# A change to a kernel

A Trainium2 kernel in Tile. Each change is traced through the code before it is run; then its result is given, and at the end why.

## The inputs

From the reference program:

~~~python
kernel_name = 'mk_conv_preact_d2_conv_nchw768_32eb48'
~~~

The reference program's inputs, by name, type and shape:

~~~text
x: float32 [2, 768, 64, 64]
L0_conv_in_proj_w: float32 [1536, 768]
L0_conv_conv_w: float32 [1536, 1, 3, 3]
L0_conv_conv_b: float32 [1536]
L0_conv_x_proj_w: float32 [56, 1536]
L0_conv_dt_w: float32 [1, 1536, 48]
L0_conv_dt_b: float32 [1, 1536]
L0_conv_A_log: float32 [1, 1536, 4]
L0_conv_D_param: float32 [1, 1536]
L0_conv_ln_g: float32 [1536]
L0_conv_ln_b: float32 [1536]
L0_conv_out_proj_w: float32 [768, 1536]
L1_conv_W_qkv: float32 [768, 768]
L1_conv_W_out: float32 [768, 768]
L1_conv_temp: float32 [12, 1]
~~~

## The kernel

This version passes the check below. Parts that the changes do not touch are left out, as marked.

~~~python
from contextlib import ExitStack
import concourse.bass as bass
import concourse.tile as tile
from concourse import mybir
from concourse._compat import with_exitstack
F32 = mybir.dt.float32
AF = mybir.ActivationFunctionType
ALU = mybir.AluOpType
AX = mybir.AxisListType
PSUM = bass.MemoryType.PSUM
DRAM = bass.MemoryType.DRAM
P = 128
NB, DM, H, W = 2, 768, 64, 64
L = H * W
DI = 2 * DM
R = DM // 16
NS = 4
RX = R + 2 * NS
KM = DM // P
KI = DI // P
G = 32
GC = DM // G
HEADS = 12
HD = DM // HEADS
EPS = 1e-5
TR = 8
TL = TR * W
NT = H // TR
NI = NB * NT
NQ0 = NI * KI
QL = 512
NQ = L // QL
NB4 = QL // P
PC_W, PC_A, PC_D, PC_CB, PC_DB, PC_G, PC_B, PC_N = 0, 9, 13, 14, 15, 16, 17, 18
EXPLN_SET = "natural_log_exp_and_others"
SILU_SET = "silu_and_others"
SOFTPLUS_SET = "softplus"
DMA_TAPS = ((0, 2, 6), (0, 2, 6), (0, 2, 6), (0, 2))
PE_TAPS = ((), (), (1,), (1, 7))
FILL_TAPS = (1,)
AHEAD = 15
BEHIND = 12
N_SLOT = AHEAD + BEHIND + 9 + 9 + 1
N_WEIGHT = 4
N_MORE = 29
N_TAIL = BEHIND + 3 + AHEAD + 2
XD2 = 64
XM = XD2 + R
# ... lines 49 to 52 left out
):
    ident, ones, eps_c = consts
    wp = ctx.enter_context(tc.tile_pool(name="l0w", bufs=1))
    right = ExitStack()
    r0 = right.enter_context(tc.tile_pool(name="l0r", bufs=1, side="right"))
    pc = wp.tile([P, KI, PC_N], F32, name="pc")
    nc.sync.dma_start(pc, pc_in)
    comb = wp.tile([P, 2, P], F32, name="comb")
    nc.sync.dma_start(comb, comb_in)
    xsum = r0.tile([P, XM], F32, name="xsum")
    nc.sync.dma_start(xsum, xsum_in)
    pick = wp.tile([2, P + 1], F32, name="pick")
    nc.sync.dma_start(pick, pick_in)
    xp_w = r0.tile([P, KI, XD2], F32, name="xp_w")
    dt_w = r0.tile([XM, KI // 2, P], F32, name="dt_w")
    neg_a = r0.tile([P, KI, NS], F32, name="neg_a")
    bias_o = wp.tile([P, KM], F32, name="bias_o")
    xscale = [wp.tile([P, KM], F32, name=f"xscale{b}") for b in range(NB)]
    xbias = [wp.tile([P, KM], F32, name=f"xbias{b}") for b in range(NB)]
    xv = [x[b].rearrange("(k p) h w -> p k (h w)", p=P) for b in range(NB)]
    gp = ctx.enter_context(tc.tile_pool(name="l0gn", bufs=1))
    st_in = [gp.tile([P, KM, L // 512, 6], F32, name="st_in")] * NB
    mv_in = [gp.tile([P, KM, 2], F32, name=f"mv_in{b}") for b in range(NB)]
    xs_bufs = [r0.tile([P, TR + 2, W + 2], F32, name=f"xs{j}") for j in range(2)]
    carry = [r0.tile([P, 2, W], F32, name=f"carry{c}") for c in range(KI)]
    state = [r0.tile([P, NS], F32, name=f"state{c}") for c in range(KI)]
    zeros = r0.tile([P, W + 2], F32, name="zeros")
# ... lines 80 to 84 left out
    xd = r0.tile([XM, TL], F32, name="xd")
    rs = wp.tile([P, TL], F32, name="rs")
    slots = [wp.tile([P, TL], F32, name=f"u{j}") for j in range(N_SLOT)]
    def take():
        return slots.pop(0)
    give = slots.append
    wst = [wp.tile([P, KM * P], F32, name=f"w{j}") for j in range(N_WEIGHT)]
    def take_w(chunks):
        return wst.pop(0).rearrange("p (k m) -> p k m", k=chunks)
    def give_w(w):
        wst.append(w.rearrange("p k m -> p (k m)"))
    wk = ctx.enter_context(tc.tile_pool(name="l0wk", bufs=2))
    psA = ctx.enter_context(tc.tile_pool(name="l0_psa", bufs=1, space=PSUM))
    psC = ctx.enter_context(tc.tile_pool(name="l0_psc", bufs=1, space=PSUM))
    psZ = ctx.enter_context(tc.tile_pool(name="l0_psz", bufs=1, space=PSUM))
    psX = ctx.enter_context(tc.tile_pool(name="l0_psx", bufs=1, space=PSUM))
    psO = ctx.enter_context(tc.tile_pool(name="l0_pso", bufs=1, space=PSUM))
    psS = ctx.enter_context(tc.tile_pool(name="l0_pss", bufs=1, space=PSUM))
    acc = psC.tile([P, 512], F32, tag="acc", name="acc_mark")
    nc.tensor.matmul(acc, ident, xs_bufs[0][:, :TR, :W], start=True, stop=True)
    pieces = {}
    def gn_load(b, v):
        k, h = divmod(v, L // 512)
        if b == 0:
            pieces[b, v] = take()
        else:
            tag, bufs = (("delta", 3), ("sq", 3), ("du", 2))[v % 8 // 3]
            pieces[b, v] = wk.tile([P, 512], F32, tag=tag, name=f"xg{b}_{v}", bufs=bufs)
        nc.sync.dma_start(pieces[b, v], xv[b][:, k, h * 512 : (h + 1) * 512])
    def gn_piece(b, v):
        k, h = divmod(v, L // 512)
        piece = pieces.pop((b, v))
        nc.vector.bn_stats(st_in[b][:, k, h, :], piece)
        if b == 0:
            give(piece)
    def gn_parts(name, mv, mean, rstd, then):
        st = {"held": []}
        def load(what):
            if what in st:
                return
            if what == "avg":
                st["held"] = [take()]
                st["avg"] = st["held"][0][:, : KM * G].rearrange("p (k g) -> p k g", g=G)
                nc.sync.dma_start(st["avg"], gavg_in)
            else:
                st["held"] = [take(), take()]
                st["sel"] = []
                for h, t in enumerate(st["held"]):
                    t = t[:G, : KM // 2 * P].rearrange("g (k p) -> g k p", p=P)
                    nc.sync.dma_start(t, gsel_in[:, h * (KM // 2) : (h + 1) * (KM // 2), :])
                    st["sel"] += [t[:, k, :] for k in range(KM // 2)]
        def done(what):
            st.pop(what)
            for t in st["held"]:
                give(t)
        def average(src):
            st["ps"] = psZ.tile([P, 512], F32, tag="pz", name=f"pg_{name}")
            for k in range(KM):
                nc.tensor.matmul(st["ps"][:G, 0:1], st["avg"][:, k, :], src[:, k : k + 1], start=(k == 0), stop=(k == KM - 1))
            done("avg")
        def groups():
            st["gs"] = gp.tile([G, 1], F32, tag="gn_g", name=f"gs_{name}")
            nc.vector.tensor_copy(st["gs"], st["ps"][:G, 0:1])
        def spread_groups():
            st["ps"] = psZ.tile([P, 512], F32, tag="pz", name=f"pb_{name}")
            for k in range(KM):
                nc.tensor.matmul(st["ps"][:, k : k + 1], st["sel"][k], st["gs"], start=True, stop=True)
            done("sel")
        d = gp.tile([P, KM], F32, tag="gn_d", name=f"d_{name}")
        def deviations():
            nc.vector.tensor_copy(mean, st["ps"][:, :KM])
            nc.vector.tensor_sub(d, mv[:, :, 0], mean)
            nc.vector.tensor_mul(d, d, d)
            nc.vector.tensor_add(d, d, mv[:, :, 1])
        def variance():
            nc.vector.tensor_scalar_add(d, st["ps"][:, :KM], EPS)
            nc.scalar.activation(d, d, AF.Sqrt)
        def end():
            nc.vector.reciprocal(rstd, d)
            then()
        nothing = lambda: None
        return [
            (lambda: load("avg"), lambda: average(mv[:, :, 0]), groups),
            (lambda: load("sel"), spread_groups, deviations),
            (lambda: load("avg"), lambda: average(d), groups),
            (lambda: load("sel"), spread_groups, variance),
            (nothing, nothing, end),
        ]
    def gn_finish(b):
        for k in range(KM):
            nc.vector.bn_aggr(mv_in[b][:, k, :], st_in[b][:, k, :, :])
        mean = gp.tile([P, KM], F32, name=f"xmean{b}")
        def then():
            nc.vector.tensor_mul(xbias[b], mean, xscale[b])
            nc.vector.tensor_scalar_mul(xbias[b], xbias[b], -1.0)
            nc.vector.tensor_scalar_mul(stats1[b][:, :, 2 * NT], mv_in[b][:, :, 0], -1.0)
        return gn_parts(f"x{b}", mv_in[b], mean, xscale[b], then)
    HM = DM // 2
    def out_weights_load(sp):
        wg = sp.tile([P, KI, DM], F32, name="wg")
        for k in range(0, KI, 3):
            nc.sync.dma_start(wg[:, k : k + 3, :], out_wT[k * P : (k + 3) * P, :].rearrange("(k p) m -> p k m", p=P))
        return wg
    def out_weights(sp, wg):
        gb = psO.tile([P, 2, 512], F32, tag="po", name="pgb")
        for e in range(2):
            for k in range(KI):
                nc.tensor.matmul(
                    gb[:2, e, :HM], pc[:, k, PC_G : PC_B + 1], wg[:, k, e * HM : (e + 1) * HM], start=(k == 0), stop=(k == KI - 1)
                )
        rows = sp.tile([2, 2, HM], F32, name="gb_rows")
        nc.scalar.copy(rows, gb[:2, :, :HM])
        rv = rows.rearrange("r e m -> r (e m)")
        pb = psS.tile([P, 512], F32, tag="st", name="pbo")
        for m in range(KM):
            nc.tensor.matmul(pb[:, m : m + 1], rv[:, m * P : (m + 1) * P], pick[:, P : P + 1], start=True, stop=True)
        nc.scalar.copy(bias_o, pb[:, :KM])
        wm = psO.tile([P, 2, 512], F32, tag="po", name="pwm")
        for e in range(2):
            nc.tensor.matmul(wm[:, e, :HM], pick[:, :P], rows[:, e, :], start=True, stop=True)
        wmean = sp.tile([P, 2, HM], F32, name="wmean")
        nc.scalar.copy(wmean, wm[:, :, :HM])
        for k in range(KI):
            nc.gpsimd.tensor_scalar_mul(wg[:, k, :], wg[:, k, :], pc[:, k, PC_G : PC_G + 1])
            nc.gpsimd.tensor_sub(wg[:, k, :], wg[:, k, :], wmean.rearrange("p e m -> p (e m)"))
    def out_weights_store(wg, k):
        nc.sync.dma_start(
            wo_dr[:, k // 3, :, k % 3, :].rearrange("q p m -> p q m"), wg[:, k, :].rearrange("p (q m) -> p q m", m=2 * P)
        )
    us, deltas, dus, sqs, tms = {}, {}, {}, {}, {}
    xts, x0s, wis, wos, pas, accs, dgs, pxs, pzs, sts, pos, xrs = {}, {}, {}, {}, {}, {}, {}, {}, {}, {}, {}, {}
    def where(n):
        i, c = divmod(n, KI)
        return i, c, i // NT, i % NT
    def load_x(i, k):
        b, t = divmod(i, NT)
        xt = take()
        n = min(TL, L - W - t * TL)
        nc.sync.dma_start(xt[:, :n], xv[b][:, k, W + t * TL : W + t * TL + n])
        if n < TL and b + 1 < NB:
            nc.sync.dma_start(xt[:, n:], xv[b + 1][:, k, : TL - n])
        xts[i, k] = xt
    def norm_x(i, k):
        b, t = divmod(i, NT)
        n = min(TL, L - W - t * TL)
        for bb, c in ((b, slice(0, n)), (b + 1, slice(n, TL))):
            if bb < NB and c.start < TL:
                nc.scalar.activation(
                    xts[i, k][:, c], xts[i, k][:, c], AF.Identity, bias=xbias[bb][:, k : k + 1], scale=xscale[bb][:, k : k + 1]
                )
    def load_wi(n):
        w = take_w(KM)
        nc.sync.dma_start(w, in_wP[n % KI])
        wis[n] = w
    def load_wo(g):
        r = g % KI
        w = take_w(3)
        nc.sync.dma_start(w, wo_dr[r // 4, r % 4])
        wos[g] = w
    def row0(n):
        if n == 0:
            x0s["tile"] = take()
            x0s[0] = x0s["tile"][:, : KM * W].rearrange("p (k w) -> p k w", w=W)
            nc.sync.dma_start(x0s[0], xv[0][:, :, :W])
            for k in range(KM):
                nc.scalar.activation(
                    x0s[0][:, k, :], x0s[0][:, k, :], AF.Identity, bias=xbias[0][:, k : k + 1], scale=xscale[0][:, k : k + 1]
                )
        p0 = psZ.tile([P, 512], F32, tag="pz", name=f"pa0_{n}")
        for k in range(KM):
            nc.tensor.matmul(p0[:, :W], wis[n][:, k, :], x0s[0][:, k, :], start=(k == 0), stop=(k == KM - 1))
        nc.scalar.copy(carry[n][:, 1, :], p0[:, :W])
        if n == KI - 1:
            give(x0s.pop("tile"))
    def in_proj(n):
        i, c, b, t = where(n)
        nn = TL if t < NT - 1 or b + 1 < NB else TL - W
        w = wis.pop(n)
        pa = psA.tile([P, 512], F32, tag="psa", name=f"pa{n}")
        for k in range(KM):
            nc.tensor.matmul(pa[:, :nn], w[:, k, :], xts[i, k][:, :nn], start=(k == 0), stop=(k == KM - 1))
        pas[n] = pa
        give_w(w)
        if c == KI - 1:
            for k in range(KM):
                give(xts.pop((i, k)))
    def in_proj_evict(n):
# ... lines 272 to 279 left out
        else:
            nc.scalar.copy(xs[:, TR + 1, :], zeros)
            if b + 1 < NB:
                nc.scalar.copy(carry[c][:, 0, :], zeros[:, :W])
                nc.scalar.copy(carry[c][:, 1, :], pa[:, (TR - 1) * W :])
    def dma_taps(a):
        return DMA_TAPS[a % 4] if a >= AHEAD else ()
    def pe_taps(a):
        return PE_TAPS[a % 4] if a >= AHEAD else FILL_TAPS
    def diag(a):
        c = a % KI
        dg = wk.tile([P, 2, P], F32, tag="dg", name=f"dg{a}")
        for q, j in enumerate(pe_taps(a)):
            nc.scalar.activation(dg[:, q, :], ident, AF.Copy, scale=pc[:, c, PC_W + j : PC_W + j + 1])
        dgs[a] = dg
    def tap_act(a):
        acc = psC.tile([P, 512], F32, tag="acc", name=f"acc{a}")
        nc.scalar.activation(
            acc.rearrange("p (h w) -> p h w", w=W), xs_bufs[a % 2][:, 1 : 1 + TR, 1 : 1 + W], AF.Copy,
            scale=pc[:, a % KI, PC_W + 4 : PC_W + 5],
        )
        accs[a] = acc
    def taps_act(a):
        xs, c = xs_bufs[a % 2], a % KI
        tms[a] = (tm_bufs[a % 2], tm_bufs[2], tm_bufs[3 + a % 2])
        for tm, j in zip(tms[a], dma_taps(a)):
            dy, dx = divmod(j, 3)
            nc.scalar.activation(
                tm.rearrange("p (h w) -> p h w", w=W), xs[:, dy : dy + TR, dx : dx + W], AF.Copy,
                scale=pc[:, c, PC_W + j : PC_W + j + 1],
            )
    def taps_dma_sum(a, q):
        nc.gpsimd.dma_start(tms[a][0], tms[a][q], accum_op=ALU.add)
    def taps_dma(a):
        nc.gpsimd.dma_start(us[a], tms.pop(a)[0], accum_op=ALU.add)
    def taps_pe(a):
        xs, dg = xs_bufs[a % 2], dgs.pop(a)
        for q, j in enumerate(pe_taps(a)):
            dy, dx = divmod(j, 3)
            nc.tensor.matmul(
                accs[a], dg[:, q, :], xs[:, dy : dy + TR, dx : dx + W], start=False, stop=(j == pe_taps(a)[-1]),
                skip_group_check=True,
            )
    def taps_dve(a):
        c = a % KI
        taps = [j for j in range(9) if j != 4 and j not in pe_taps(a) + dma_taps(a)]
        xs, acc = xs_bufs[a % 2], accs.pop(a).rearrange("p (h w) -> p h w", w=W)
        u = take()
        us[a] = u
        for j in taps:
            dy, dx = divmod(j, 3)
            dst = u.rearrange("p (h w) -> p h w", w=W) if j == taps[-1] else acc
            nc.vector.scalar_tensor_tensor(
                dst, xs[:, dy : dy + TR, dx : dx + W], pc[:, c, PC_W + j : PC_W + j + 1], acc, ALU.mult, ALU.add
            )
    def silu(a):
        nc.scalar.activation(us[a], us[a], AF.Silu, bias=pc[:, a % KI, PC_CB : PC_CB + 1])
    def x_proj_pair(a):
        i, c, b, t = where(a)
        if c == 0:
            pxs[i] = psX.tile([P, 512], F32, tag="px", name=f"px{i}")
        for e in range(2):
            nc.tensor.matmul(
                pxs[i][e * XD2 : (e + 1) * XD2, :], xp_w[:, c + e, :], us[a + e], start=(c == 0), stop=(c == KI - 2)
            )
    def x_halves(i):
        xe = take()
        nc.scalar.copy(xe, pxs.pop(i))
        pxs["halves"] = xe
    def x_sum(i):
        px = psX.tile([P, 512], F32, tag="px", name=f"pxs{i}")
        nc.tensor.matmul(px[:XM, :], xsum, pxs["halves"], start=True, stop=True)
        give(pxs.pop("halves"))
        pxs["sum"] = px
    def x_dbl(i):
        nc.scalar.copy(xd, pxs.pop("sum")[:XM, :])
        nc.sync.dma_start(bc_dr[i], xd[R : R + 2 * NS, :])
    def load_bc(i, h):
        nc.sync.dma_start(bc[:, h * NS : (h + 1) * NS, :], bc_dr[i][h * NS : (h + 1) * NS, :].partition_broadcast(P))
    def dt_pair(g):
        pz = psZ.tile([P, 2, 512], F32, tag="pz", name=f"pz{g}")
        for e in range(2):
            r = slice(e * XD2, e * XD2 + R)
            nc.tensor.matmul(pz[:, e, :], dt_w[r, (g % KI) // 2, :], xd[r, :], start=True, stop=True)
        pzs[g] = pz
    def softplus_pair(g):
        pz = pzs.pop(g)
        for e in range(2):
            deltas[g + e] = wk.tile([P, TL], F32, tag="delta", name=f"dl{g + e}", bufs=3)
            nc.scalar.activation(deltas[g + e], pz[:, e, :], AF.Softplus, bias=pc[:, (g + e) % KI, PC_DB : PC_DB + 1])
    def exps(g):
        c = g % KI
        for n in range(NS):
            nc.scalar.activation(das[g % 2][:, n, 1:], deltas[g], AF.Exp, scale=neg_a[:, c, n : n + 1])
    def du(g):
        dus[g] = wk.tile([P, TL], F32, tag="du", name=f"du{g}")
        nc.gpsimd.tensor_mul(dus[g], deltas.pop(g), us[g])
    def ysums(g, n):
        return ysum[:, n * (1 + g % 2), :]
    def sum1(g):
        da = das[g % 2]
        nc.gpsimd.tensor_add(ysum[:, 0 : 2 + g % 2 : 1 + g % 2, :], da[:, 0:2, 1:], da[:, 2:4, 1:])
    def d_times_u(g):
        nc.scalar.activation(us[g], us[g], AF.Copy, scale=pc[:, g % KI, PC_D : PC_D + 1])
    def y_dma(g, n):
        nc.gpsimd.dma_start(us[g], ysums(g, n), accum_op=ALU.add)
    def scan(g):
        i, c, b, t = where(g)
        nc.vector.tensor_mul(s[:, :, 1:], dus.pop(g).unsqueeze(1).to_broadcast([P, NS, TL]), bc[:, :NS, :])
        sf = s.rearrange("p n l -> p (n l)")
        nc.vector.tensor_tensor_scan(sf, das[g % 2].rearrange("p n l -> p (n l)"), sf, 0.0, ALU.mult, ALU.add)
    def state_in(g):
        i, c, b, t = where(g)
        nc.scalar.copy(s[:, :, 0], state[c] if t else zeros[:, :NS])
    def times_c(g):
        nc.vector.tensor_mul(das[g % 2][:, :, 1:], s[:, :, 1:], bc[:, NS:, :])
    def state_out(g):
        i, c, b, t = where(g)
        if t < NT - 1:
            nc.scalar.copy(state[c], s[:, :, TL])
    def square(g):
        sqs[g] = wk.tile([P, TL], F32, tag="sq", name=f"sq{g}", bufs=3)
        nc.scalar.activation(sqs[g], us[g], AF.Square)
    def sums_pair(g):
        i, c, b, t = where(g)
        if c == 0:
            sts[i] = psS.tile([P, 512], F32, tag="st", name=f"st{i}")
        st = sts[i]
        for j in range(4):
            e = j % 2
            src = us[g + e] if j < 2 else sqs.pop(g + e)
            nc.tensor.matmul(st[32 * j : 32 * (j + 1), :], ones[:, :32], src, start=(c == 0), stop=(c == KI - 2))
    def norm_sums(i):
        pt = wk.tile([P, TL], F32, tag="sq", name=f"pt{i}", bufs=3)
        nc.scalar.copy(pt, sts.pop(i))
        sqs["pt"] = pt
    def norm_rs(i):
        pt = sqs.pop("pt")
        pm = psZ.tile([P, 2, 512], F32, tag="pz", name=f"pm{i}")
        for e in range(2):
            nc.tensor.matmul(pm[:, e, :], comb[:, e, :], pt, start=True, stop=True)
        mu2 = wk.tile([P, TL], F32, tag="sq", name=f"mu2_{i}", bufs=3)
        nc.scalar.activation(mu2, pm[:, 0, :], AF.Square)
        return pm, mu2
    def norm_rs2(i, pm, mu2):
        nc.vector.scalar_tensor_tensor(mu2, mu2, -1.0, pm[:, 1, :], ALU.mult, ALU.add)
        nc.vector.tensor_scalar_max(mu2, mu2, 0.0)
        nc.scalar.activation(rs, mu2, AF.Ln, bias=eps_c)
        nc.scalar.activation(rs, rs, AF.Exp, scale=-0.5)
    def load_xr(g):
        i, r = (g - BEHIND) // KI, g % KI
        b, t = divmod(i, NT)
        for e in range(2):
            m = 2 * (r // 4) + e
            xr = take()
            nc.sync.dma_start(xr, xv[b][:, m, t * TL : (t + 1) * TL])
            xrs[i, m] = xr
    def out_proj(g):
# ... lines 438 to 440 left out
        if r % 4 == 0:
            pos[0] = psO.tile([P, 2, 512], F32, tag="po", name=f"po{g}")
        po = pos[0]
# ... lines 444 to 451 left out
    def out_evict(g):
        po = pos[0]
        i, r = (g - 1 - BEHIND) // KI, (g - 1) % KI
        b, t = divmod(i, NT)
        for e in range(2):
            m = 2 * (r // 4) + e
            xr = xrs[i, m]
            nc.vector.tensor_mul(po[:, e, :], po[:, e, :], rs)
            nc.vector.scalar_tensor_tensor(xr, po[:, e, :], bias_o[:, m : m + 1], xr, ALU.add, ALU.add)
            nc.sync.dma_start(x1[b][m * P : (m + 1) * P, t * TL : (t + 1) * TL], xr)
    def out_sums(g):
        i, r = (g - 3 - BEHIND) // KI, (g - 3) % KI
        b, t = divmod(i, NT)
        for e in range(2):
            m = 2 * (r // 4) + e
            xr = xrs.pop((i, m))
            junk = take()
            give(junk)
            for q, f in enumerate((AF.Identity, AF.Square)):
                nc.scalar.activation(
                    junk, xr, f, bias=stats1[b][:, m, 2 * NT : 2 * NT + 1], accum_out=stats1[b][:, m, q * NT + t : q * NT + t + 1]
                )
            give(xr)
    scale1 = [gp.tile([P, KM], F32, name=f"scale1_{b}") for b in range(NB)]
    bias1 = [gp.tile([P, KM], F32, name=f"bias1_{b}") for b in range(NB)]
    ss = [gp.tile([P, KM, NQ], F32, name=f"ss{b}") for b in range(NB)]
    x1s, w1s, pis, pits, ats, dots, phs = {}, {}, {}, {}, {}, {}, {}
    def gn_next(b):
        mv = gp.tile([P, KM, 2], F32, name=f"mv1_{b}")
        for q in range(2):
            nc.vector.tensor_reduce(mv[:, :, q], stats1[b][:, :, q * NT : (q + 1) * NT], AX.X, ALU.add)
        nc.vector.tensor_scalar_mul(mv, mv, 1.0 / L)
        sq = gp.tile([P, KM], F32, name=f"msq{b}")
        nc.vector.tensor_mul(sq, mv[:, :, 0], mv[:, :, 0])
        nc.vector.tensor_sub(mv[:, :, 1], mv[:, :, 1], sq)
        nc.vector.tensor_scalar_max(mv[:, :, 1], mv[:, :, 1], 0.0)
        nc.vector.tensor_sub(mv[:, :, 0], mv[:, :, 0], stats1[b][:, :, 2 * NT])
        mean = gp.tile([P, KM], F32, name=f"mean1_{b}")
        def then():
            nc.vector.tensor_mul(bias1[b], mean, scale1[b])
            nc.vector.tensor_scalar_mul(bias1[b], bias1[b], -1.0)
        return gn_parts(f"y{b}", mv, mean, scale1[b], then)
    def load_x1(b, j, k):
        x1s[b, j, k] = take()
        nc.sync.dma_start(x1s[b, j, k], x1[b][k * P : (k + 1) * P, j * QL : (j + 1) * QL])
    def norm_x1(b, j, k):
        nc.scalar.activation(
            x1s[b, j, k], x1s[b, j, k], AF.Identity, bias=bias1[b][:, k : k + 1], scale=scale1[b][:, k : k + 1]
        )
    def load_w1(src):
        w = take_w(KM)
        nc.sync.dma_start(w, src)
        return w
    def p1_mm(d, w, pa, ks):
        b, j, m = d
        for k in ks:
            nc.tensor.matmul(pa, w[:, k, :], x1s[b, j, k], start=(k == 0), stop=(k == KM - 1))
        if ks[-1] == KM - 1:
            give_w(w)
        if m == KM - 1 and ks[-1] == KM - 1:
            for k in range(KM):
                give(x1s.pop((b, j, k)))
    def p1_evict(d, pa):
        b, j, m = d
        w = take()
        nc.scalar.copy(w, pa)
        nc.scalar.activation(pa, pa, AF.Square, accum_out=ss[b][:, m, j : j + 1])
        w1s[b, m, j] = w
    def p3_load(d):
        b, j, m = d
        xr = take()
        nc.sync.dma_start(xr, x1[b][m * P : (m + 1) * P, j * QL : (j + 1) * QL])
        return load_w1(woutP[m]), xr
    def p3_scale(d, w):
        nc.gpsimd.tensor_mul(w, w, ats[d[0]].unsqueeze(2).to_broadcast([P, KM, P]))
    def p3_mm(d, w, po, ks):
        b, j, m = d
        for k in ks:
            nc.tensor.matmul(po, w[:, k, :], w1s[b, k, j], start=(k == 0), stop=(k == KM - 1))
        if ks[-1] == KM - 1:
            give_w(w)
        if m == KM - 1 and ks[-1] == KM - 1:
            for k in range(KM):
                give(w1s.pop((b, k, j)))
    def p3_evict(d, po, xr):
        b, j, m = d
        nc.vector.tensor_add(xr, po, xr)
        nc.sync.dma_start(out[b][m * P : (m + 1) * P, j * QL : (j + 1) * QL], xr)
        give(xr)
# ... lines 541 to 549 left out
    def next_x1(d):
        at = TILES1.index(d[:2]) + 1
        return [TILES1[at] + (k,) for k in range(d[2] + 1)] if at < len(TILES1) else []
    def half_a():
# ... lines 554 to 567 left out
        bank, tag = ((psA, "psa"), (psC, "acc"))[p % 2]
        cur["ps"] = bank.tile([P, 512], F32, tag=tag, name=f"mm{p}")
        (p1_mm if kind == "p1" else p3_mm)(d, ready[p][0], cur["ps"], range(3))
    def half_b():
        p = cur["p"]
        kind, d = order[p]
        (p1_mm if kind == "p1" else p3_mm)(d, ready[p][0], cur["ps"], range(3, KM))
        if kind == "p1":
            p1_evict(d, cur["ps"])
            for t in cur["new"]:
                norm_x1(*t)
        else:
            p3_evict(d, cur["ps"], ready[p][1])
        ready[p] = None
        cur["p"] += 1
    def product(n=1):
        for _ in range(n):
            half_a()
            half_b()
    def squares(b, j):
        for m in range(KM):
            w2 = take()
            nc.scalar.activation(w2, w1s[b, m, j], AF.Square)
            sqs[b, j, m] = w2
    def head_weights(b):
        nrm = gp.tile([P, KM], F32, name=f"nrm{b}")
        nc.vector.tensor_reduce(nrm, ss[b], AX.X, ALU.add)
        nc.vector.tensor_scalar_max(nrm, nrm, 1e-24)
        nc.vector.reciprocal(nrm, nrm)
        nc.vector.tensor_mul(nrm, nrm, temp)
        nc.vector.tensor_mul(gcol, hcol, nrm.unsqueeze(2).to_broadcast([P, KM, 32]))
    def head_rows(b, j):
        pr = psX.tile([P, 512], F32, tag="px", name=f"pr{b}_{j}")
        for m in range(KM):
            w2 = sqs.pop((b, j, m))
            r = 32 * (m % 4)
            nc.tensor.matmul(pr[r : r + 32, :], gcol[:, m, :], w2, start=(m < 4), stop=(m in (2, 3, 4, 5)))
            give(w2)
        lt = wk.tile([P, QL], F32, tag="du", name=f"lt{b}_{j}", bufs=2)
        nc.scalar.copy(lt, pr)
        pits["lt"] = lt
    def head_columns(b, j):
        pl = psX.tile([P, 512], F32, tag="px", name=f"pl{b}_{j}")
        plv = pl[:, : NB4 * HEADS].rearrange("p (q h) -> p q h", h=HEADS)
        lt = pits.pop("lt")
        for q in range(NB4):
            nc.tensor.matmul(plv[:, q, :], lt[:, q * P : (q + 1) * P], hsel, start=True, stop=True)
        pis["l"] = plv
    def softmax_a(b, j):
        plv = pis.pop("l")
        mx = small.tile([P, NB4], F32, tag="mx", name=f"mx{b}_{j}")
        nc.vector.tensor_reduce(mx, plv, AX.X, ALU.max)
        e = small.tile([P, NB4, HEADS], F32, tag="e", name=f"e{b}_{j}")
        nc.vector.tensor_sub(e, plv, mx.unsqueeze(2).to_broadcast([P, NB4, HEADS]))
        nc.scalar.activation(e, e, AF.Exp)
        pis["e"] = e
    def softmax_b(b, j):
        e = pis.pop("e")
        sm = small.tile([P, NB4], F32, tag="sm", name=f"sm{b}_{j}")
# ... lines 627 to 632 left out
        pt = psS.tile([P, 512], F32, tag="st", name=f"pt{b}_{j}")
# ... lines 634 to 637 left out
        pit = wk.tile([P, QL], F32, tag="delta", name=f"pit{b}_{j}", bufs=3)
        nc.scalar.copy(pit, pt)
        pits[b, j] = pit
    def spread(b, j, ms):
        for m in ms:
            if m in (0, 4):
                pits["z"] = psZ.tile([P, 2, 512], F32, tag="pz", name=f"ppz{b}_{j}_{m}")
            if m == 2:
                pits["o"] = psO.tile([P, 2, 512], F32, tag="po", name=f"ppo{b}_{j}")
            pb = pits["o" if m in (2, 3) else "z"][:, m % 2, :]
            r = 32 * (m % 4)
            nc.tensor.matmul(pb, esel[r : r + HEADS, m, :], pits[b, j][r : r + HEADS, :], start=True, stop=True)
            pits[b, j, m] = pb
    def times_pi(b, j, ms):
        for m in ms:
            w, v = w1s[b, m, j], take()
            nc.vector.tensor_mul(v, pits.pop((b, j, m)), w)
            w1s[b, m, j] = v
            pis[b, j, m] = w
    def pi_sums(b, j, ms):
        for m in ms:
            w = pis.pop((b, j, m))
            nc.vector.tensor_tensor_reduce(w, w1s[b, m, j], w, 1.0, 0.0, ALU.mult, ALU.add, dots[b][:, m, j : j + 1])
            give(w)
    def attention(b, lead, more):
        dots[b] = gp1.tile([P, KM, NQ], F32, name=f"dots{b}")
        phs[b] = gp1.tile([P, NQ, HEADS], F32, name=f"ph{b}")
# ... lines 665 to 692 left out
        ph = gp1.tile([P, HEADS], F32, name=f"phs{b}")
        nc.vector.tensor_reduce(ph, phs[b].rearrange("p j h -> p h j"), AX.X, ALU.add)
        product()
        pp = psS.tile([P, 512], F32, tag="st", name=f"pp{b}")
        nc.tensor.matmul(pp[:, :HEADS], ones, ph, start=True, stop=True)
        ppv = pp[:, :HEADS].rearrange("p (m e) -> p m e", e=2)
        rp = gp1.tile([P, KM], F32, name=f"rp{b}")
# ... lines 700 to 703 left out
        at = gp1.tile([P, KM], F32, name=f"at{b}")
# ... lines 705 to 707 left out
        nc.vector.reciprocal(at, at)
        nc.vector.tensor_scalar_mul(at, at, -1.0)
        ats[b] = at
        product(more)
    norms = {}
    N_PIECE = KM * (L // 512)
    PER_STEP = 3
    with tc.manual_schedule():
        for v in range(N_PIECE):
            gn_load(0, v)
            gn_piece(0, v)
        for k in range(KM):
            load_x(0, k)
        load_wi(0)
        nc.sync.dma_start(xp_w, xp_wP)
        nc.sync.dma_start(dt_w, dt_wP)
        for load, pe, dve in gn_finish(0):
            load()
            pe()
            dve()
        for k in range(KM):
            norm_x(0, k)
        nc.scalar.activation(neg_a, pc[:, :, PC_A : PC_A + NS], AF.Exp)
        nc.scalar.mul(neg_a, neg_a, -1.0)
        def step(g, prep=None):
            a, n = g + AHEAD, g + AHEAD + 2
            v = n
            do_b, do_c = 0 <= g < NQ0, BEHIND <= g < NQ0 + BEHIND
            if n + 1 < NQ0:
                load_wi(n + 1)
            elif NQ0 <= n + 1 < NQ0 + N_TAIL:
                wis[n + 1] = load_w1(qkvP[(n + 1) % KM])
            if BEHIND <= g + 1 < NQ0 + BEHIND:
                load_wo(g + 1)
            if do_c and g % 4 == 3:
                load_xr(g)
            if n < KI:
                row0(n)
            for q in range(v * PER_STEP, min((v + 1) * PER_STEP, N_PIECE)):
                gn_load(1, q)
            xd_now = g % KI == KI - 2 and 0 <= g // KI + 1 < NI
            if xd_now:
                x_halves(g // KI + 1)
# ... lines 751 to 754 left out
            elif n < NQ0 + N_TAIL:
                pas[n] = psA.tile([P, 512], F32, tag="psa", name=f"pq{n}")
# ... lines 757 to 763 left out
            if 0 <= a < NQ0:
                taps_dve(a)
            if BEHIND < g <= NQ0 + BEHIND and (g - BEHIND) % 4 == 0:
                out_evict(g)
            for q in range((v - 1) * PER_STEP, min(v * PER_STEP, N_PIECE)):
                if q >= 0:
                    gn_piece(1, q)
            if BEHIND + 2 < g and (g - BEHIND) % 4 == 2:
                out_sums(g)
            if 0 <= a + 1 < NQ0:
# ... lines 774 to 802 left out
            elif n < NQ0 + N_TAIL:
                d = P1[n - NQ0][1]
                p1_evict(d, pas.pop(n))
                for k in {2: [0], 3: [1], 4: [2], 5: [3, 4, 5]}.get(d[2], []):
                    load_x1(0, d[1] + 1, k)
                for k in {3: [0], 4: [1], 5: [2, 3, 4, 5]}.get(d[2], []):
                    norm_x1(0, d[1] + 1, k)
            if AHEAD <= a + 1 < NQ0:
                taps_act(a + 1)
            if 0 <= g - 3 < NQ0:
                square(g - 3)
            rs_now = g % KI == 3 and BEHIND < g < NQ0 + BEHIND
            if rs_now:
                norm_sums(g // KI - 1)
# ... lines 817 to 820 left out
            late_tap = AHEAD <= a < NQ0 and len(dma_taps(a)) > 2
            if late_tap:
                taps_dma_sum(a, 2)
            if 0 <= g - 1 < NQ0:
# ... lines 825 to 827 left out
            if AHEAD <= a < NQ0 and not late_tap:
                taps_dma(a)
            if AHEAD <= a + 1 < NQ0:
                taps_dma_sum(a + 1, 1)
            if late_tap:
                taps_dma(a)
            if do_b:
# ... lines 835 to 861 left out
            if prep:
                prep()
            if do_silu:
                for q in range(0, 4, 2):
                    x_proj_pair(a - 4 + q)
            if (v - 1) * PER_STEP == N_PIECE:
                norms[g + 2] = gn_finish(1)
            if g == NQ0 // NB + 2 * KI:
                norms[g + 2] = gn_next(0)
# ... lines 871 to 874 left out
        with tc.tile_pool(name="l0st", bufs=1, side="right") as sp:
            wg = out_weights_load(sp)
            for g in range(-AHEAD - 2, -1):
                step(g, (lambda: out_weights(sp, wg)) if g == -AHEAD + 5 else None)
                if g >= -AHEAD + 7:
                    for k in ((g + AHEAD - 7) * 2, (g + AHEAD - 7) * 2 + 1):
                        if k < KI:
                            out_weights_store(wg, k)
        late = right.enter_context(tc.tile_pool(name="l0l", bufs=1, side="right"))
        bc = late.tile([P, 2 * NS, TL], F32, name="bc")
        ysum = late.tile([P, 3, TL], F32, name="ysum")
        tm_bufs = [late.tile([P, TL], F32, name=f"tm{j}") for j in range(5)]
        das = [late.tile([P, NS, TL + 1], F32, name=f"da{j}") for j in range(2)]
        for da in das:
            nc.gpsimd.memset(da[:, :, 0], 0.0)
        s = late.tile([P, NS, TL + 1], F32, name="s")
# ... lines 891 to 893 left out
        gp1 = ctx.enter_context(tc.tile_pool(name="l1c", bufs=1, side="right"))
        small = ctx.enter_context(tc.tile_pool(name="l1k", bufs=2, side="right"))
        slots += [gp1.tile([P, TL], F32, name=f"v{j}") for j in range(N_MORE)]
        temp = gp1.tile([P, KM], F32, name="temp")
        nc.sync.dma_start(temp, temp_c)
        hcol = gp1.tile([P, KM, 32], F32, name="hcol")
        nc.sync.dma_start(hcol, hcol_in)
        gcol = gp1.tile([P, KM, 32], F32, name="gcol")
        hsel = gp1.tile([P, HEADS], F32, name="hsel")
        nc.sync.dma_start(hsel, hsel_in)
        esel = gp1.tile([P, KM, P], F32, name="esel")
        nc.sync.dma_start(esel, esel_in)
        pi4 = [gp1.tile([P, NB4, 4, 32], F32, name=f"pi4_{j}") for j in range(2)]
# ... lines 907 to 910 left out
        for load, pe, dve in gn_next(1):
# ... lines 912 to 923 left out
):
    nc = tc.nc
    keep = ctx.enter_context(tc.tile_pool(name="keep", bufs=1))
    dram = ctx.enter_context(tc.tile_pool(name="dram", bufs=1, space=DRAM))
    x1 = [dram.tile([DM, L], F32, name=f"x1_{b}") for b in range(NB)]
    stats1 = [keep.tile([P, KM, 2 * NT + 1], F32, name=f"stats1_{b}") for b in range(NB)]
    ident = keep.tile([P, P], F32, name="ident")
    nc.sync.dma_start(ident, ident_in)
    ones = keep.tile([P, P], F32, name="ones")
    nc.vector.memset(ones, 1.0)
    eps_c = keep.tile([P, 1], F32, name="eps_c")
    nc.vector.memset(eps_c, EPS)
    consts = (ident, ones, eps_c)
    wo_dr = dram.tile([KM // 2, KI // 3, P, 3, 2 * P], F32, name="wo_dr")
    bc_dr = [dram.tile([2 * NS, TL], F32, name=f"bc_dr{i}") for i in range(NI)]
# ... lines 939 to 942 left out
def kernel(**inputs):
# ... lines 944 to 946 left out
    a = {k: np.asarray(v) for k, v in inputs.items()}
    def rows(v, n):
        return v.reshape(KI, P, n).transpose(1, 0, 2)
    p0 = "L0_conv_"
    pc = np.concatenate(
        [
            rows(a[p0 + "conv_w"], 9),
            rows(a[p0 + "A_log"], NS),
            rows(a[p0 + "D_param"], 1),
            rows(a[p0 + "conv_b"], 1),
# ... lines 957 to 967 left out
    gsel[ch // GC, ch] = 1.0
    comb = np.zeros((P, 2, P), np.float32)
    comb[[0, 32], 0, :] = 1.0 / DI
    comb[[64, 96], 1, :] = 1.0 / DI
    pick = np.zeros((2, P + 1), np.float32)
    pick[0, :P] = 1.0 / DI
    pick[1, P] = 1.0
    hcol = np.zeros((P, KM, 32), np.float32)
    for m in range(KM):
        hcol[np.arange(P), m, 2 * m + np.arange(P) // HD] = 1.0
    hd = np.arange(HEADS)
    hsel = np.zeros((P, HEADS), np.float32)
# ... lines 980 to 983 left out
    def by_chunk(w):
        return w.T.reshape(KM, P, -1, P).transpose(2, 1, 0, 3)
# ... lines 986 to 1019 left out
    args = {
        k: nc.dram_tensor(k, v.shape, mybir.dt.from_np(v.dtype), kind="ExternalInput").ap() for k, v in arrays.items()
    }
    out = nc.dram_tensor("out", (NB, DM, H, W), F32, kind="ExternalOutput").ap()
# ... lines 1024 to 1028 left out
~~~

## The check

Each version is built for the chip and then run in the instruction-level simulator with its race detector on. The run must end, and the outputs must be finite and agree with the reference within bounds. A version can fail by a data race, a semaphore race, a deadlock, NaN or inf, wrong values, a read of memory that it has not written, or a refusal by the build. The simulator fills memory that was never written with NaN and refuses most reads of bytes that still belong to an earlier tile. Tile gives a tile its slot at its first write; tiles of one tag take their slots in the order in which the code first writes them, while other ready work may be reordered; a deadlock over slots is found when the kernel is built.

## Change 1, to the kernel above

~~~diff
--- before.py
+++ after.py
@@ -37,7 +37,7 @@
 SOFTPLUS_SET = "softplus"
 DMA_TAPS = ((0, 2, 6), (0, 2, 6), (0, 2, 6), (0, 2))
 PE_TAPS = ((), (), (1,), (1, 7))
-FILL_TAPS = (1,)
+FILL_TAPS = (0, 2)
 AHEAD = 15
 BEHIND = 12
 N_SLOT = AHEAD + BEHIND + 9 + 9 + 1
@@ -61,7 +61,7 @@
     nc.sync.dma_start(comb, comb_in)
     xsum = r0.tile([P, XM], F32, name="xsum")
     nc.sync.dma_start(xsum, xsum_in)
-    pick = wp.tile([2, P + 1], F32, name="pick")
+    pick = wp.tile([P, P + 1], F32, name="pick")
     nc.sync.dma_start(pick, pick_in)
     xp_w = r0.tile([P, KI, XD2], F32, name="xp_w")
     dt_w = r0.tile([XM, KI // 2, P], F32, name="dt_w")
@@ -103,9 +103,11 @@
     acc = psC.tile([P, 512], F32, tag="acc", name="acc_mark")
     nc.tensor.matmul(acc, ident, xs_bufs[0][:, :TR, :W], start=True, stop=True)
     pieces = {}
+    N_PIECE = KM * (L // 512)
+    N_EARLY = (N_PIECE, N_PIECE // 2)
     def gn_load(b, v):
         k, h = divmod(v, L // 512)
-        if b == 0:
+        if v < N_EARLY[b]:
             pieces[b, v] = take()
         else:
             tag, bufs = (("delta", 3), ("sq", 3), ("du", 2))[v % 8 // 3]
@@ -115,28 +117,29 @@
         k, h = divmod(v, L // 512)
         piece = pieces.pop((b, v))
         nc.vector.bn_stats(st_in[b][:, k, h, :], piece)
-        if b == 0:
+        if v < N_EARLY[b]:
             give(piece)
-    def gn_parts(name, mv, mean, rstd, then):
-        st = {"held": []}
+    def gn_parts(name, mv, mean, rstd, then, keep=False):
+        st, held = {}, {"avg": [], "sel": []}
         def load(what):
             if what in st:
                 return
             if what == "avg":
-                st["held"] = [take()]
-                st["avg"] = st["held"][0][:, : KM * G].rearrange("p (k g) -> p k g", g=G)
+                held["avg"] = [take()]
+                st["avg"] = held["avg"][0][:, : KM * G].rearrange("p (k g) -> p k g", g=G)
                 nc.sync.dma_start(st["avg"], gavg_in)
             else:
-                st["held"] = [take(), take()]
+                held["sel"] = [take(), take()]
                 st["sel"] = []
-                for h, t in enumerate(st["held"]):
+                for h, t in enumerate(held["sel"]):
                     t = t[:G, : KM // 2 * P].rearrange("g (k p) -> g k p", p=P)
                     nc.sync.dma_start(t, gsel_in[:, h * (KM // 2) : (h + 1) * (KM // 2), :])
                     st["sel"] += [t[:, k, :] for k in range(KM // 2)]
         def done(what):
-            st.pop(what)
-            for t in st["held"]:
-                give(t)
+            if not keep:
+                st.pop(what)
+                for t in held[what]:
+                    give(t)
         def average(src):
             st["ps"] = psZ.tile([P, 512], F32, tag="pz", name=f"pg_{name}")
             for k in range(KM):
@@ -162,6 +165,9 @@
         def end():
             nc.vector.reciprocal(rstd, d)
             then()
+            if keep:
+                for t in held["avg"] + held["sel"]:
+                    give(t)
         nothing = lambda: None
         return [
             (lambda: load("avg"), lambda: average(mv[:, :, 0]), groups),
@@ -170,43 +176,44 @@
             (lambda: load("sel"), spread_groups, variance),
             (nothing, nothing, end),
         ]
-    def gn_finish(b):
+    def gn_aggregate(b):
         for k in range(KM):
             nc.vector.bn_aggr(mv_in[b][:, k, :], st_in[b][:, k, :, :])
+    def gn_finish(b):
         mean = gp.tile([P, KM], F32, name=f"xmean{b}")
         def then():
             nc.vector.tensor_mul(xbias[b], mean, xscale[b])
             nc.vector.tensor_scalar_mul(xbias[b], xbias[b], -1.0)
             nc.vector.tensor_scalar_mul(stats1[b][:, :, 2 * NT], mv_in[b][:, :, 0], -1.0)
-        return gn_parts(f"x{b}", mv_in[b], mean, xscale[b], then)
-    HM = DM // 2
-    def out_weights_load(sp):
-        wg = sp.tile([P, KI, DM], F32, name="wg")
-        for k in range(0, KI, 3):
-            nc.sync.dma_start(wg[:, k : k + 3, :], out_wT[k * P : (k + 3) * P, :].rearrange("(k p) m -> p k m", p=P))
-        return wg
-    def out_weights(sp, wg):
+        return gn_parts(f"x{b}", mv_in[b], mean, xscale[b], then, keep=(b == 0))
+    def out_weights_load(wg, k):
+        nc.sync.dma_start(wg[:, k : k + 3, :], out_wT[k * P : (k + 3) * P, :].rearrange("(k p) m -> p k m", p=P))
+    MG = 2 * P
+    def out_weights_rows(wg, rows):
         gb = psO.tile([P, 2, 512], F32, tag="po", name="pgb")
-        for e in range(2):
-            for k in range(KI):
+        for k in range(KI):
+            for j in range(KM // 2):
                 nc.tensor.matmul(
-                    gb[:2, e, :HM], pc[:, k, PC_G : PC_B + 1], wg[:, k, e * HM : (e + 1) * HM], start=(k == 0), stop=(k == KI - 1)
+                    gb[32 * j : 32 * j + 2, 0, :MG], pc[:, k, PC_G : PC_B + 1], wg[:, k, j * MG : (j + 1) * MG],
+                    start=(k == 0), stop=(k == KI - 1),
                 )
-        rows = sp.tile([2, 2, HM], F32, name="gb_rows")
-        nc.scalar.copy(rows, gb[:2, :, :HM])
-        rv = rows.rearrange("r e m -> r (e m)")
+        for j in range(KM // 2):
+            nc.scalar.copy(rows[32 * j : 32 * j + 2, :], gb[32 * j : 32 * j + 2, 0, :MG])
+    def out_weights_mean(rows, wmean):
         pb = psS.tile([P, 512], F32, tag="st", name="pbo")
-        for m in range(KM):
-            nc.tensor.matmul(pb[:, m : m + 1], rv[:, m * P : (m + 1) * P], pick[:, P : P + 1], start=True, stop=True)
+        wm = psO.tile([P, 2, 512], F32, tag="po", name="pwm")
+        for j in range(KM // 2):
+            r = slice(32 * j, 32 * j + 2)
+            for e in range(2):
+                m = 2 * j + e
+                nc.tensor.matmul(pb[:, m : m + 1], rows[r, e * P : (e + 1) * P], pick[r, P : P + 1], start=True, stop=True)
+            nc.tensor.matmul(wm[:, j // 2, j % 2 * MG : (j % 2 + 1) * MG], pick[r, :P], rows[r, :], start=True, stop=True)
+        nc.scalar.copy(wmean[:, : 2 * MG], wm[:, 0, :])
+        nc.scalar.copy(wmean[:, 2 * MG :], wm[:, 1, :MG])
         nc.scalar.copy(bias_o, pb[:, :KM])
-        wm = psO.tile([P, 2, 512], F32, tag="po", name="pwm")
-        for e in range(2):
-            nc.tensor.matmul(wm[:, e, :HM], pick[:, :P], rows[:, e, :], start=True, stop=True)
-        wmean = sp.tile([P, 2, HM], F32, name="wmean")
-        nc.scalar.copy(wmean, wm[:, :, :HM])
-        for k in range(KI):
-            nc.gpsimd.tensor_scalar_mul(wg[:, k, :], wg[:, k, :], pc[:, k, PC_G : PC_G + 1])
-            nc.gpsimd.tensor_sub(wg[:, k, :], wg[:, k, :], wmean.rearrange("p e m -> p (e m)"))
+    def out_weights_scale(wg, wmean, k):
+        nc.scalar.activation(wg[:, k, :], wg[:, k, :], AF.Copy, scale=pc[:, k, PC_G : PC_G + 1])
+        nc.gpsimd.tensor_sub(wg[:, k, :], wg[:, k, :], wmean)
     def out_weights_store(wg, k):
         nc.sync.dma_start(
             wo_dr[:, k // 3, :, k % 3, :].rearrange("q p m -> p q m"), wg[:, k, :].rearrange("p (q m) -> p q m", m=2 * P)
@@ -241,15 +248,16 @@
         w = take_w(3)
         nc.sync.dma_start(w, wo_dr[r // 4, r % 4])
         wos[g] = w
+    def load_x0():
+        x0s["tile"] = take()
+        x0s[0] = x0s["tile"][:, : KM * W].rearrange("p (k w) -> p k w", w=W)
+        nc.sync.dma_start(x0s[0], xv[0][:, :, :W])
+    def norm_x0():
+        for k in range(KM):
+            nc.vector.tensor_scalar(
+                x0s[0][:, k, :], x0s[0][:, k, :], xscale[0][:, k : k + 1], xbias[0][:, k : k + 1], ALU.mult, ALU.add
+            )
     def row0(n):
-        if n == 0:
-            x0s["tile"] = take()
-            x0s[0] = x0s["tile"][:, : KM * W].rearrange("p (k w) -> p k w", w=W)
-            nc.sync.dma_start(x0s[0], xv[0][:, :, :W])
-            for k in range(KM):
-                nc.scalar.activation(
-                    x0s[0][:, k, :], x0s[0][:, k, :], AF.Identity, bias=xbias[0][:, k : k + 1], scale=xscale[0][:, k : k + 1]
-                )
         p0 = psZ.tile([P, 512], F32, tag="pz", name=f"pa0_{n}")
         for k in range(KM):
             nc.tensor.matmul(p0[:, :W], wis[n][:, k, :], x0s[0][:, k, :], start=(k == 0), stop=(k == KM - 1))
@@ -283,9 +291,9 @@
                 nc.scalar.copy(carry[c][:, 0, :], zeros[:, :W])
                 nc.scalar.copy(carry[c][:, 1, :], pa[:, (TR - 1) * W :])
     def dma_taps(a):
-        return DMA_TAPS[a % 4] if a >= AHEAD else ()
+        return DMA_TAPS[a % 4] if a >= AHEAD else FILL_TAPS
     def pe_taps(a):
-        return PE_TAPS[a % 4] if a >= AHEAD else FILL_TAPS
+        return PE_TAPS[a % 4] if a >= AHEAD else ()
     def diag(a):
         c = a % KI
         dg = wk.tile([P, 2, P], F32, tag="dg", name=f"dg{a}")
@@ -301,7 +309,7 @@
         accs[a] = acc
     def taps_act(a):
         xs, c = xs_bufs[a % 2], a % KI
-        tms[a] = (tm_bufs[a % 2], tm_bufs[2], tm_bufs[3 + a % 2])
+        tms[a] = (tm_bufs[a % 2], tm_bufs[2], tm_bufs[3 + a % 2]) if a >= AHEAD else (take(), take())
         for tm, j in zip(tms[a], dma_taps(a)):
             dy, dx = divmod(j, 3)
             nc.scalar.activation(
@@ -310,8 +318,13 @@
             )
     def taps_dma_sum(a, q):
         nc.gpsimd.dma_start(tms[a][0], tms[a][q], accum_op=ALU.add)
+        if a < AHEAD:
+            give(tms[a][q])
     def taps_dma(a):
-        nc.gpsimd.dma_start(us[a], tms.pop(a)[0], accum_op=ALU.add)
+        tm = tms.pop(a)[0]
+        nc.gpsimd.dma_start(us[a], tm, accum_op=ALU.add)
+        if a < AHEAD:
+            give(tm)
     def taps_pe(a):
         xs, dg = xs_bufs[a % 2], dgs.pop(a)
         for q, j in enumerate(pe_taps(a)):
@@ -710,31 +723,40 @@
         ats[b] = at
         product(more)
     norms = {}
-    N_PIECE = KM * (L // 512)
-    PER_STEP = 3
+    at = [0, 2, 3, 5, 6, 8, 9, 11, 12, 14, 15, 17, 18, 20, 21, 23, 24]
+    by_step = [range(N_PIECE // 2 + p, N_PIECE // 2 + q) for p, q in zip(at, at[1:])]
     with tc.manual_schedule():
         for v in range(N_PIECE):
             gn_load(0, v)
             gn_piece(0, v)
+        gn_aggregate(0)
+        parts = gn_finish(0)
+        for load, pe, dve in parts[:2]:
+            load()
         for k in range(KM):
             load_x(0, k)
         load_wi(0)
+        load_x0()
+        for v in range(N_EARLY[1]):
+            gn_load(1, v)
+        load_wi(1)
         nc.sync.dma_start(xp_w, xp_wP)
         nc.sync.dma_start(dt_w, dt_wP)
-        for load, pe, dve in gn_finish(0):
-            load()
+        for load, pe, dve in parts:
             pe()
             dve()
+        norm_x0()
         for k in range(KM):
             norm_x(0, k)
-        nc.scalar.activation(neg_a, pc[:, :, PC_A : PC_A + NS], AF.Exp)
-        nc.scalar.mul(neg_a, neg_a, -1.0)
+        for v in range(N_EARLY[1]):
+            gn_piece(1, v)
         def step(g, prep=None):
             a, n = g + AHEAD, g + AHEAD + 2
             v = n
             do_b, do_c = 0 <= g < NQ0, BEHIND <= g < NQ0 + BEHIND
             if n + 1 < NQ0:
-                load_wi(n + 1)
+                if n + 1 not in wis:
+                    load_wi(n + 1)
             elif NQ0 <= n + 1 < NQ0 + N_TAIL:
                 wis[n + 1] = load_w1(qkvP[(n + 1) % KM])
             if BEHIND <= g + 1 < NQ0 + BEHIND:
@@ -743,7 +765,7 @@
                 load_xr(g)
             if n < KI:
                 row0(n)
-            for q in range(v * PER_STEP, min((v + 1) * PER_STEP, N_PIECE)):
+            for q in by_step[v] if v < len(by_step) else ():
                 gn_load(1, q)
             xd_now = g % KI == KI - 2 and 0 <= g // KI + 1 < NI
             if xd_now:
@@ -765,9 +787,8 @@
                 taps_dve(a)
             if BEHIND < g <= NQ0 + BEHIND and (g - BEHIND) % 4 == 0:
                 out_evict(g)
-            for q in range((v - 1) * PER_STEP, min(v * PER_STEP, N_PIECE)):
-                if q >= 0:
-                    gn_piece(1, q)
+            for q in by_step[v - 1] if 0 < v <= len(by_step) else ():
+                gn_piece(1, q)
             if BEHIND + 2 < g and (g - BEHIND) % 4 == 2:
                 out_sums(g)
             if 0 <= a + 1 < NQ0:
@@ -807,7 +828,7 @@
                     load_x1(0, d[1] + 1, k)
                 for k in {3: [0], 4: [1], 5: [2, 3, 4, 5]}.get(d[2], []):
                     norm_x1(0, d[1] + 1, k)
-            if AHEAD <= a + 1 < NQ0:
+            if 0 <= a + 1 < NQ0:
                 taps_act(a + 1)
             if 0 <= g - 3 < NQ0:
                 square(g - 3)
@@ -818,16 +839,16 @@
                 sum1(g - 1)
             if do_b:
                 du(g)
-            late_tap = AHEAD <= a < NQ0 and len(dma_taps(a)) > 2
+            late_tap = 0 <= a < NQ0 and len(dma_taps(a)) > 2
             if late_tap:
                 taps_dma_sum(a, 2)
             if 0 <= g - 1 < NQ0:
                 y_dma(g - 1, 0)
             if 0 <= g - 2 < NQ0:
                 y_dma(g - 2, 1)
-            if AHEAD <= a < NQ0 and not late_tap:
+            if 0 <= a < NQ0 and not late_tap:
                 taps_dma(a)
-            if AHEAD <= a + 1 < NQ0:
+            if 0 <= a + 1 < NQ0:
                 taps_dma_sum(a + 1, 1)
             if late_tap:
                 taps_dma(a)
@@ -864,7 +885,8 @@
             if do_silu:
                 for q in range(0, 4, 2):
                     x_proj_pair(a - 4 + q)
-            if (v - 1) * PER_STEP == N_PIECE:
+            if v == len(by_step) + 1:
+                gn_aggregate(1)
                 norms[g + 2] = gn_finish(1)
             if g == NQ0 // NB + 2 * KI:
                 norms[g + 2] = gn_next(0)
@@ -873,13 +895,22 @@
             if g + 2 in norms:
                 norms[g + 2][0][0]()
         with tc.tile_pool(name="l0st", bufs=1, side="right") as sp:
-            wg = out_weights_load(sp)
-            for g in range(-AHEAD - 2, -1):
-                step(g, (lambda: out_weights(sp, wg)) if g == -AHEAD + 5 else None)
-                if g >= -AHEAD + 7:
-                    for k in ((g + AHEAD - 7) * 2, (g + AHEAD - 7) * 2 + 1):
-                        if k < KI:
-                            out_weights_store(wg, k)
+            wg = sp.tile([P, KI, DM], F32, name="wg")
+            rows = sp.tile([P, MG], F32, name="gb_rows")
+            wmean = sp.tile([P, DM], F32, name="wmean")
+            first = -AHEAD - 2
+            ready_w = {7: (0, 1), 8: (2, 3), 9: (4,), 11: (5, 6), 12: (7, 8), 13: (9, 10), 15: (11,)}
+            prep = {4: lambda: out_weights_rows(wg, rows), 5: lambda: out_weights_mean(rows, wmean)}
+            for v in range(AHEAD + 1):
+                if v < 4:
+                    out_weights_load(wg, 3 * v)
+                step(first + v, prep.get(v))
+                if v == 0:
+                    nc.scalar.activation(neg_a, pc[:, :, PC_A : PC_A + NS], AF.Exp)
+                    nc.scalar.mul(neg_a, neg_a, -1.0)
+                for k in ready_w.get(v, ()):
+                    out_weights_scale(wg, wmean, k)
+                    out_weights_store(wg, k)
         late = right.enter_context(tc.tile_pool(name="l0l", bufs=1, side="right"))
         bc = late.tile([P, 2 * NS, TL], F32, name="bc")
         ysum = late.tile([P, 3, TL], F32, name="ysum")
@@ -969,9 +1000,9 @@
     comb = np.zeros((P, 2, P), np.float32)
     comb[[0, 32], 0, :] = 1.0 / DI
     comb[[64, 96], 1, :] = 1.0 / DI
-    pick = np.zeros((2, P + 1), np.float32)
-    pick[0, :P] = 1.0 / DI
-    pick[1, P] = 1.0
+    pick = np.zeros((P, P + 1), np.float32)
+    pick[0::32, :P] = 1.0 / DI
+    pick[1::32, P] = 1.0
     hcol = np.zeros((P, KM, 32), np.float32)
     for m in range(KM):
         hcol[np.arange(P), m, 2 * m + np.arange(P) // HD] = 1.0
~~~

### Trace

1. The diff, hunk by hunk.
- `FILL_TAPS` becomes (0, 2) and serves `dma_taps` for a < 15; `pe_taps` is then empty.
- `pick` grows to [128, 129]; the host fills rows 0::32 and 1::32.
- `gn_load`/`gn_piece`: `N_EARLY` = (48, 24), so batch 1 pieces 0..23 come from `slots`.
- `gn_parts` keeps one held list per table; `keep` delays the gives to `end`.
- `gn_aggregate` is split from `gn_finish`.
- `out_weights` is split in four: banks of `pgb`, `pwm` (tag po) and `pbo` (tag st), tiles `rows` [128, 256], `wmean` [128, 768].
- `load_x0`/`norm_x0` leave `row0`; the normalisation moves to VectorE.
- `taps_act`, `taps_dma_sum`, `taps_dma` take and give slots for a < 15.
- Prologue reordered; `by_step` schedules pieces 24..47; `neg_a` moves to v == 0; `prep` at v = 4, 5; `ready_w` from v = 7.

2. Slots in the prologue. N_SLOT = 15+12+9+9+1 = 46. Batch 0 pieces are taken and given one at a time. Then avg 1, sel 2, `load_x` 6, x0 1, batch 1 pieces 24: 34 of 46 held. With `keep`, `done` leaves `st["avg"]` and `st["sel"]`, so the second `average` and `spread_groups` find them without a load, and `end` gives all three. The 24 pieces return before the first step. In the fill, taps add at most two slots beside up to 15 `us`, and up to 9 x tiles; the list does not empty.

3. `st_in` is one tile for both batches. Does batch 1 overwrite statistics too early? `gn_aggregate(0)` is written right after the 48 batch 0 pieces and before any `gn_piece(1, v)`, and Tile tracks that write after the reads. `at` has 17 entries, so 16 ranges cover 24..47. Loads run at v = 0..15, `bn_stats` at v = 1..16, `gn_aggregate(1)` at v = 17, the same step as before ((17-1)*3 = 48). Each step holds 1 or 2 pieces: v=0 has 24, 25 (delta, 3 bufs); v=1 has 26 (delta); v=2 has 27, 28 (sq). Each is released a step later, so at most 3 of a tag are live for delta and sq, and 30, 31 use the two du bufs.

4. Weights. Step v=0 has n = 0: `1 in wis`, so the load is skipped; `wis[0]` and `wis[1]` hold two of four buffers. At v=1, n+1 = 2 is loaded. `row0(0)` reads `x0s[0]`, written by `load_x0` and `norm_x0` after `end` has produced `xscale[0]` and `xbias[0]`. `neg_a` is first read in `exps` at g >= 0, long after v == 0.

5. Fill taps. For a = 0, `taps_act(0)` runs at g = -16, writes taps 0 and 2 into two slots; `taps_dma_sum(0, 1)` adds them and gives the second. At g = -15 `taps_dve(0)` does taps 1, 3, 5, 6, 7, 8 on top of tap 4, and `taps_dma(0)` adds the sum into `us[0]`; all nine taps are counted once. `late_tap` is false since the length is 2. At a+1 = 15 (g = -1) `tm_bufs` exists, the loop having ended at g = -2. An empty `pe_taps` already occurs for a % 4 = 0, 1; the lines calling `diag` and `taps_pe` are left out (step).

6. `out_weights_rows`. Outputs are partitions 0-1, 32-33, 64-65 of bank 0 of `gb`, columns 0..255. Three groups are open at once, each with `start=(k == 0)`. The Trainium skill, "PSUM — Partial Sum Buffer", states that a first matmul clears bits only on the quadrants it writes, and that groups in different quadrants of a bank are independent. Quadrants 0, 1, 2 are distinct, so sums hold. All operands span 128 partitions, one row tile. `wg` chunks are loaded at v = 0..3, before v = 4. The copies fill `rows` at exactly the partitions later read through `r`.

7. `out_weights_mean`, values. `pb[:, m]` = beta row of columns m*128.., since `pick[32j+1, 128]` = 1 and `pick[32j, 128]` = 0. `wm` for j = 0, 1, 2 lands in bank 0 columns 0..255, bank 0 columns 256..511, bank 1 columns 0..255. The copies read bank 0 whole and bank 1 columns 0..255, all written. Every matmul is a single group, and clearing bits leaves data. The arithmetic matches the old form.

8. `out_weights_mean`, banks. The operands are `rows[r, ...]` and `pick[r, ...]` with r starting at 0, 32, 64 and K = 2. The Trainium skill, "TensorE: Matmul & The Clock Gate", states that the row tile follows from the operands' start partition and that matmuls in distinct row groups run concurrently, starting a few ns apart. TensorE order:
- j=0, row tile 0: `pb[:,0]`, `pb[:,1]`, `wm` bank 0 columns 0..255.
- j=1, row tile 32: `pb[:,2]`, `pb[:,3]`, `wm` bank 0 columns 256..511.
- j=2, row tile 64: `pb[:,4]`, `pb[:,5]`, `wm` bank 1.
All outputs cover 128 partitions. `pb` is one bank written from three row tiles; `wm` bank 0 from two.

9. Does anything order them? All of `rows` is written at v = 4, so its waits can be met before j=0 starts and tie j=1 to no j=0 matmul. The columns are disjoint, so no data dependence links them, and Tile gives two TensorE instructions queue order only. No instruction that waits on j=0 stands between `wm` at j=0 and the j=1 matmuls; only two one-column matmuls separate the two 256-column writes of bank 0. The PSUM page of the Trainium skill warns that different row tiles may not access one bank at the same time, that software must synchronise them, and that this raises a collision or gives silently wrong sums at 1-2 columns. In-order completion does not prevent overlap. The existing row-tiled code keeps banks apart: `dt_pair` writes `pz[:, e, :]` per row tile, and `spread` sends m % 4 = 0..3 to four banks. The old `out_weights` used partitions 0-1 only. The new code has unordered writes from different row tiles into one bank.

10. Remaining places. `out_weights_scale` scales `wg[:, k, :]` on ScalarE after the v = 4 matmuls have read it, then GpSimd subtracts `wmean`, all SBUF. `ready_w` covers k = 0..11 once; the last store is at v = 15 (g = -2), and `load_wo` first runs at g = 11. Space: `pick` keeps 516 bytes per partition, `rows` shrinks from 3072 to 1024 bytes, `wmean` stays 3072.

11. Weighing. Slots, statistics, taps and values close on printed lines. The one fault is the bank sharing of steps 8 and 9, present on every schedule at v = 5. A builder check refusing it, or a detector that accepts it, are the alternatives, and neither is printed. The forecast is a PSUM bank conflict on `pbo` and `pwm` bank 0, reported as a data race.

Verdict before the run: it fails with a data race (chance of passing: 24 in 100).

### Result

The version failed with a data race.

~~~text
PsumBankConflict: PSUM bank conflict (core 0): PE WRITE(pbo_709) and the earlier PE WRITE(pbo_709) both use PSUM bank 7, partitions 0-31, and nothing orders them: the earlier instruction is PE instruction #135 and engine PE is only synchronized with PE instructions through #121. PSUM collision: two Tensor Engine matmuls from different row tiles (stationary operands at SBUF partitions 0 and 32, tiling mode 32x128) write the same PSUM bank quadrant (partitions 0-127 and 0-127) without ordering. The PE array runs different row tiles of one tiling mode concurrently; on trn2 this is NRT error 1004 (PSUM_COLLISION) at 4 or more fp32 columns per matmul and silently wrong sums at 1-2 columns.
Prior Instruction I-712 :  PE Matmult out=[dt.float32@pbo_709_set+1:[[512, 128], [1, 1]]] in=[dt.float32@pick_99_set+128:[[129, 2], [1, 1]], dt.float32@gb_rows_464_set+128:[[256, 2], [1, 128]]] start_tensor_calc=True stop_tensor_calc=True tile_size=(32, 128) tile_position=(0, 0) 
Current Instruction I-714 :  PE Matmult out=[dt.float32@pbo_709_set+2:[[512, 128], [1, 1]]] in=[dt.float32@pick_99_set+4256:[[129, 2], [1, 1]], dt.float32@gb_rows_464_set+8192:[[256, 2], [1, 128]]] start_tensor_calc=True stop_tensor_calc=True tile_size=(32, 128) tile_position=(32, 0) 
~~~

## Trying a fix

Steps 8 and 9 found this fault: I-712 (`pb[:, 1:2]`, row tile 0) and I-714 (`pb[:, 2:3]`, row tile 32) both write `pbo`, PSUM bank 7, and PE is synchronized only through #121. Bank 0 of `pwm` has the same slip, so both need mending.

~~~diff
--- before.py
+++ after.py
@@ -203,13 +203,15 @@
         pb = psS.tile([P, 512], F32, tag="st", name="pbo")
         wm = psO.tile([P, 2, 512], F32, tag="po", name="pwm")
+        banks = (wm[:, 0, :], wm[:, 1, :], pb)
         for j in range(KM // 2):
             r = slice(32 * j, 32 * j + 2)
             for e in range(2):
-                m = 2 * j + e
-                nc.tensor.matmul(pb[:, m : m + 1], rows[r, e * P : (e + 1) * P], pick[r, P : P + 1], start=True, stop=True)
-            nc.tensor.matmul(wm[:, j // 2, j % 2 * MG : (j % 2 + 1) * MG], pick[r, :P], rows[r, :], start=True, stop=True)
-        nc.scalar.copy(wmean[:, : 2 * MG], wm[:, 0, :])
-        nc.scalar.copy(wmean[:, 2 * MG :], wm[:, 1, :MG])
-        nc.scalar.copy(bias_o, pb[:, :KM])
+                nc.tensor.matmul(
+                    banks[j][:, MG + e : MG + e + 1], rows[r, e * P : (e + 1) * P], pick[r, P : P + 1], start=True, stop=True
+                )
+            nc.tensor.matmul(banks[j][:, :MG], pick[r, :P], rows[r, :], start=True, stop=True)
+        for j in range(KM // 2):
+            nc.scalar.copy(wmean[:, j * MG : (j + 1) * MG], banks[j][:, :MG])
+            nc.scalar.copy(bias_o[:, 2 * j : 2 * j + 2], banks[j][:, MG : MG + 2])
     def out_weights_scale(wg, wmean, k):
         nc.scalar.activation(wg[:, k, :], wg[:, k, :], AF.Copy, scale=pc[:, k, PC_G : PC_G + 1])
~~~

Row tiles 0, 32 and 64 now each own one of the three banks already allocated, so no bank is written from two row tiles. Each bank uses 258 of 512 columns; later starts clear bits and leave data. The copies fill all 768 columns of `wmean` and 6 of `bias_o`. No space is added. The remaining risk is a later fault that this race hid, in the fill taps or left-out lines. Chance of passing: 82 in 100.

The patched version passed the check.

The pass confirms that one bank per row tile ends the reported conflict; the patched version was not run on a chip. It cures the fault and adds no wait. Matmuls of different row tiles may still overlap, and the three column groups of `out_weights_rows` stay. The placement of the 256-column `wm` products was mended in the same edit, but no run tested it alone. The change is otherwise kept.

## Why change 1 failed

The rule is the message's own, and the Trainium skill's page on PSUM agrees: matmuls of different row tiles of one tiling mode run concurrently and may not write one bank quadrant unsynchronised, whatever columns they write. Before the change, the operands of these matmuls all started at partition 0, so there was one row tile and queue order was enough. A chip is harmed too, with silently wrong sums at 1-2 columns and error 1004 from 4 columns.

The trace in hindsight. Steps 8 and 9 decided it, and they hold. Step 2 is false in "taps add at most two slots": `taps_act(a + 1)` takes two before `taps_dma(a)` gives back the one still held for a, so the peak is three; the verdict is unaffected. Step 1 miscounts in "split in four": `out_weights` becomes three functions, `out_weights_rows`, `out_weights_mean` and `out_weights_scale`, while `out_weights_load` and `out_weights_store` already existed. The result settles the doubt of step 11: the build accepts the sharing and the detector reports it. The message names only `pbo`; the clash in bank 0 of `pwm` was not reached. Step 5 (calls of `diag`, `taps_pe`), step 4 (call of `exps`) and the x-tile count of step 2 rested on left-out lines; the patched version keeps that code and passes. So step 11 is false in "close on printed lines". Step 9 is too broad in "The old `out_weights` used partitions 0-1 only": its first matmuls read operands of 128 partitions; what held is that all its operands started at partition 0.

To carry over. When a change slices matmul operands at different start partitions among 0, 32, 64 and 96, list the row tile, PSUM bank and quadrants of each matmul in TensorE order. Two row tiles of one tiling mode writing one bank quadrant need a wait or an explicit drain, separate banks or quadrants, or operands brought into one row tile. Full-partition operands with a zero-padded selector do the last only if the other operand's unused rows are written with finite values too, since zero times NaN is NaN.
